# A change to a kernel

A Trainium2 kernel in raw Bass. Each change is traced through the code before it is run; then its result is given, and at the end why.

## The inputs

The reference program's inputs, by name, type and shape:

~~~text
L0_attn_y_all: float32 [8, 2048, 256]
L0_attn_Wq: float32 [256, 256]
L0_attn_bq: float32 [256]
L0_attn_Wk: float32 [256, 256]
L0_attn_bk: float32 [256]
L0_attn_Wv: float32 [256, 256]
L0_attn_bv: float32 [256]
L0_attn_Wo: float32 [256, 256]
L0_attn_bo: float32 [256]
L0_ffn_w_gate: float32 [704, 256]
L0_ffn_w_up: float32 [704, 256]
L0_ffn_w_down: float32 [256, 704]
~~~

## The kernel

This version passes the check below. Parts that the changes do not touch are left out, as marked.

~~~python
import concourse.bass as bass
from concourse import mybir
from contextlib import ExitStack
F32 = mybir.dt.float32
F32R = mybir.dt.float32r
BF16 = mybir.dt.bfloat16
U32 = mybir.dt.uint32
ALU = mybir.AluOpType
ACT = mybir.ActivationFunctionType
AX = mybir.AxisListType
P = 128
BATCH, SEQ, H, INNER = 8, 2048, 256, 704
KH = H // P
TILES = SEQ // P
CHUNK = 4
ROWS = CHUNK * P
CHUNKS = TILES // CHUNK
BLOCK = 16
HALF = INNER // 2
KD = 3
HPAD = KD * P
LAG = 5
QSCALE = 1.0 / 16.0
EPS = 1e-5
SIXTH = 1.0 / 6.0
NUDGE = 1.0 + 2.0 ** -22
MAGIC = 1.5 * 2.0 ** 22
EXPONENT = 0x7F800000
NEG = -1e30
FFN_TILES = 2 * INNER // P
def groups(i):
    return i // CHUNK + 1
PREP_TURNED = 8
PREP_ATTN = PREP_TURNED + 8
PREP_GU = PREP_ATTN + 20
PREP_D = PREP_GU + 10
PREP_ALL = PREP_D + 24
SETUP_BANKS = 4
GROUPS_BEFORE = [sum(groups(j) for j in range(i)) for i in range(TILES + 1)]
def program(nc, y, Wq, bq, Wk, bk, Wv, bv, Wo, bo, wg, wu, wd, out):
    ctx = ExitStack()
    with ctx:
        def sb(name, shape, dt=F32):
            return ctx.enter_context(nc.sbuf_tensor(name, shape, dt))
        def sem(name):
            return ctx.enter_context(nc.semaphore(name))
        wqk_hi, wqk_lo = sb("wqk_hi", [P, KH, H], F32R), sb("wqk_lo", [P, KH, H], F32R)
        wvo_hi, wvo_lo = sb("wvo_hi", [P, KH, H], F32R), sb("wvo_lo", [P, KH, H], F32R)
        wgu_hi, wgu_lo = sb("wgu_hi", [P, KH, 2 * INNER], F32R), sb("wgu_lo", [P, KH, 2 * INNER], F32R)
        wd_hi, wd_lo = sb("wd_hi", [P, 2 * KD, H], F32R), sb("wd_lo", [P, 2 * KD, H], F32R)
        qbias = sb("qbias", [P, KH])
# ... lines 52 to 55 left out
        mask = sb("mask", [P, P], BF16)
        minus_half = sb("minus_half", [P, 1])
        y_in = sb("y_in", [P, 2 * CHUNK, H])
        yT_hi, yT_lo = sb("yT_hi", [P, KH, SEQ], F32R), sb("yT_lo", [P, KH, SEQ], F32R)
# ... lines 60 to 64 left out
        yb = sb("yb", [P, 2, H])
        z1, x1 = sb("z1", [P, H]), sb("x1", [P, 4, H])
        xv, xp = sb("xv", [P, H]), sb("xp", [P, H])
        xq = sb("xq", [P, H])
        xT_hi, xT_lo = sb("xT_hi", [P, H], F32R), sb("xT_lo", [P, H], F32R)
        ffn = sb("ffn", [P, 4, INNER])
        gate, h, hv, hp = (ffn[:, n, :] for n in range(4))
        hq = sb("hq", [P, 2, 2, HPAD])
        hT_hi, hT_lo = sb("hT_hi", [P, 2, HPAD], F32R), sb("hT_lo", [P, 2, HPAD], F32R)
        z2, x2 = sb("z2", [P, H]), sb("x2", [P, 2, H])
        chunk_max = sb("chunk_max", [P, CHUNKS])
        row_shift = sb("row_shift", [P, 2])
        neg_max = sb("neg_max", [P, 1])
        exp_bias = sb("exp_bias", [P, 2])
        row_sum, row_inv = sb("row_sum", [P, 2]), sb("row_inv", [P, 1])
        st1, mv1, ve1, rstd1 = sb("st1", [P, 6]), sb("mv1", [P, 2]), sb("ve1", [P, 1]), sb("rstd1", [P, 1])
        st2, mv2, ve2, rstd2 = sb("st2", [P, 6]), sb("mv2", [P, 2]), sb("ve2", [P, 1]), sb("rstd2", [P, 1])
        xamax, xscale, xdiv, xinv = (sb(n, [P, H // BLOCK]) for n in ("xamax", "xscale", "xdiv", "xinv"))
        hamax, hscale, hdiv, hinv = (sb(n, [P, INNER // BLOCK]) for n in ("hamax", "hscale", "hdiv", "hinv"))
        psS = ctx.enter_context(nc.psum_tensor("psS", [P, CHUNKS * ROWS], F32))
        psA = ctx.enter_context(nc.psum_tensor("psA", [P, ROWS], F32))
        psB = ctx.enter_context(nc.psum_tensor("psB", [P, ROWS], F32))
        psC = ctx.enter_context(nc.psum_tensor("psC", [P, ROWS], F32))
        psO = ctx.enter_context(nc.psum_tensor("psO", [P, ROWS], F32))
# ... lines 89 to 104 left out
        down_done = sem("down_done")
        exp_done = sem("exp_done")
        pT_hi_set = sem("pT_hi_set")
        proj_hi_set = sem("proj_hi_set")
        v_hi_set = sem("v_hi_set")
        yT_hi_set = sem("yT_hi_set")
        xT_hi_set = sem("xT_hi_set")
        hT_hi_set = sem("hT_hi_set")
        silu_done = sem("silu_done")
        max_part = sem("max_part")
        max_merged = sem("max_merged")
        max_done = sem("max_done")
        pT_lo_set = sem("pT_lo_set")
        proj_lo_set = sem("proj_lo_set")
        v_lo_set = sem("v_lo_set")
        yT_lo_set = sem("yT_lo_set")
        xT_lo_set = sem("xT_lo_set")
        hT_lo_set = sem("hT_lo_set")
        h_done = sem("h_done")
        ln1 = sem("ln1")
        x1_done = sem("x1_done")
        x_scale = sem("x_scale")
        x_exponent = sem("x_exponent")
        x_magic = sem("x_magic")
        h_scale = sem("h_scale")
        h_exponent = sem("h_exponent")
        h_magic = sem("h_magic")
# ... lines 132 to 137 left out
        rstd2_set = sem("rstd2_set")
        x_quant = sem("x_quant")
        h_quant = sem("h_quant")
        stored = [sem(f"stored{n}") for n in range(2)]
        block = ctx.enter_context(nc.Block())
# ... lines 143 to 151 left out
        FW = FFN_TILES * H
        DW = KH * INNER
# ... lines 154 to 156 left out
        def setup_bank(n):
            return psS[:, (n % SETUP_BANKS) * ROWS:(n % SETUP_BANKS + 1) * ROWS]
        def score_bank(c):
            return psS[:, c * ROWS:(c + 1) * ROWS]
        value_bank, x_bank = score_bank(2), score_bank(3)
        def gate_bank(a):
            return score_bank(2 * a)
        def up_bank(a):
            return score_bank(2 * a + 1)
        def psAB(g):
            return psB if g % 2 else psA
        def group_width(i, g):
            return min(CHUNK, i + 1 - g * CHUNK) * P
        def blocks(ap, n=BLOCK):
            return ap.rearrange("p (b k) -> p b k", k=n)
        def spread(ap, n):
            return ap.unsqueeze(2).broadcast_to([P, n, BLOCK])
        def turns(i):
            return divmod(i, TILES)
        def after_tile(it, t, each=1, more=0):
            return it * (TILES * each) + (t * each + more)
        def after_group(it, t, g):
            on, i = turns(t)
            return it * GROUPS_BEFORE[TILES] + (on * GROUPS_BEFORE[TILES] + GROUPS_BEFORE[i] + g)
        def after_piece(it, c, more):
            return it * (KH * CHUNKS) + (KH * c + more)
        def wait(eng, semaphore, value):
            if not (isinstance(value, int) and value <= 0):
                eng.wait_ge(semaphore, value)
        def chunk_work(t):
            c, r = t // CHUNK + 1, t % CHUNK
            work = [("pair", 2 * c), ("pair", 2 * c + 1), ("piece", (c, 0)), ("piece", (c, 1))]
            if c % CHUNKS:
                return [work[r]]
            return work if r == CHUNK - 1 else []
        def work_counted(it, kind, which):
            return after_pair(it, which) if kind == "pair" else after_piece(it, which[0], which[1] + 1)
        def work_split(kind):
            return yT_lo_set if kind == "pair" else proj_lo_set
        def pair_cols(pair):
            n = pair % (TILES // 2)
            return slice(n * 2 * P, (n + 1) * 2 * P)
        def after_pair(it, pair):
            return it * (TILES // 2) + pair + 1
        def y_landed(it, t):
            return it * (16 * CHUNKS // 2) + 16 * (t // CHUNK // 2 + 1)
        def piece_dst(piece, q):
            c, m = piece
            return q[:, c % 2, m, :]
# ... lines 206 to 210 left out
        def _(sp):
            def load(batch, c):
                slot = (c % 2) * CHUNK
                sp.dma_start(y_in[:, slot:slot + CHUNK, :], y_v[batch, c % CHUNKS]).then_inc(y_loaded[c % 2], 16)
# ... lines 215 to 225 left out
            gu = blocks(raw_gu, H)
            full, rest = divmod(INNER, P)
            sp.dma_start(gu[:, 0:full, :], wg[0:full * P, :].rearrange("(j p) n -> p j n", p=P)).then_inc(ffn_loaded, 16)
            sp.dma_start(gu[0:rest, full, :], wg[full * P:INNER, :]).then_inc(ffn_loaded, 16)
            sp.dma_start(gu[rest:P, full, :], wu[0:P - rest, :]).then_inc(ffn_loaded, 16)
            sp.dma_start(gu[:, full + 1:FFN_TILES, :],
                         wu[P - rest:INNER, :].rearrange("(j p) n -> p j n", p=P)).then_inc(ffn_loaded, 16)
            sp.wait_ge(prep, PREP_ATTN)
            sp.dma_start(raw_d.rearrange("p (k n) -> p k n", n=INNER),
                         wd.rearrange("(k p) n -> p k n", p=P)).then_inc(ffn_loaded, 16)
            def step(it, t, batches):
                if t % CHUNK == CHUNK - 1:
                    wait(sp, yb_set, after_tile(it, t, more=1))
                    c = t // CHUNK + loads_early
                    on = c // CHUNKS
                    load(batches[on], c)
                if t >= LAG or not isinstance(it, int):
                    wait(sp, x2_done, after_tile(it, t - LAG, more=1))
                    sp.dma_start(out_v[after_tile(it, t - LAG)], x2[:, (t - LAG) % 2, :]).then_inc(stored[(t - LAG) % 2], 16)
            for t in range(LAG):
# ... lines 246 to 256 left out
        def _(pool):
            pool.memset(ident[:, :], 0.0).then_inc(consts_set, 1)
            pool.memset(ident_bf[:, :], 0.0).then_inc(consts_set, 1)
            pool.memset(mask[:, :], 0.0).then_inc(consts_set, 1)
            pool.memset(minus_half[:, :], -0.5).then_inc(consts_set, 1)
            pool.memset(hq[:, :, :, :], 0.0).then_inc(consts_set, 1)
            pool.memset(raw_ones, 1.0).then_inc(consts_set, 1)
# ... lines 264 to 274 left out
            def shift_product(it, t):
                wait(pool, y_loaded[(t // CHUNK) % 2], y_landed(it, t))
                wait(pool, row_shift_set, after_tile(it, t))
                pool.tensor_tensor(y_shift[:, :], y_in[:, t % (2 * CHUNK), :], shift_w[:, :],
                                   ALU.mult).then_inc(y_shift_set, 1)
            shift_product(0, 0)
            def quant_div(done, it, t, out, src, inv, n, scale):
                wait(pool, scale, after_tile(it, t, 4, 4))
                pool.tensor_tensor(blocks(out), blocks(src), spread(inv, n), ALU.mult).then_inc(done, 1)
            def quant_round(done, it, t, v, magic, ready):
                wait(pool, ready, after_tile(it, t, more=1))
                pool.tensor_tensor(v, v, magic, ALU.add).then_inc(done, 1)
                wait(pool, done, after_tile(it, t, 4, 2))
                pool.tensor_tensor(magic, v, magic, ALU.subtract).then_inc(done, 1)
                wait(pool, done, after_tile(it, t, 4, 3))
            def step(it, t):
                if t >= 3:
                    quant_div(h_quant, it, t - 3, hv, h, hinv[:, :], INNER // BLOCK, h_scale)
                if t >= 2:
                    quant_round(x_quant, it, t - 2, xv[:, :], xp[:, :], x_magic)
                    wait(pool, turned_x, after_tile(it, t - 3, more=1))
                    pool.tensor_tensor(blocks(xq[:, :]), blocks(xp[:, :]), spread(xscale[:, :], H // BLOCK),
                                       ALU.mult).then_inc(x_quant, 1)
                wait(pool, y_loaded[(t // CHUNK) % 2], y_landed(it, t))
                if t % CHUNK == CHUNK - 1:
                    wait(pool, turned_y, after_pair(it, 2 * (t // CHUNK) + 1))
                wait(pool, ln1, after_tile(it, t - 2, 5, 2))
                pool.tensor_tensor(yb[:, t % 2, :], y_in[:, t % (2 * CHUNK), :], vbias[:, :], ALU.add).then_inc(yb_set, 1)
                shift_product(it, t + 1)
                if t >= 5:
                    wait(pool, ln2, after_tile(it, t - 5, 4, 4))
                    pool.tensor_tensor(rstd2[:, :], ve2[:, :], minus_half[:, :], ALU.pow).then_inc(rstd2_set, 1)
                if t >= 3:
                    quant_round(h_quant, it, t - 3, hv, hp, h_magic)
                    wait(pool, turned_h, after_tile(it, t - 5, 2, 2))
                    pool.tensor_tensor(
                        hq[:, (t - 3) % 2, :, 0:HALF].rearrange("p a (b k) -> p a b k", k=BLOCK),
                        hp.rearrange("p (a b k) -> p a b k", a=2, k=BLOCK),
                        hscale[:, :].rearrange("p (a b) -> p a b", a=2).unsqueeze(3)
                        .broadcast_to([P, 2, HALF // BLOCK, BLOCK]),
                        ALU.mult).then_inc(h_quant, 1)
                if t >= 1:
                    wait(pool, ln1, after_tile(it, t - 1, 5, 5))
                    pool.tensor_tensor(rstd1[:, :], ve1[:, :], minus_half[:, :], ALU.pow).then_inc(rstd1_set, 1)
                    quant_div(x_quant, it, t - 1, xv[:, :], x1[:, (t - 1) % 4, :], xinv[:, :], H // BLOCK, x_scale)
            for t in range(LAG):
                step(0, t)
            with pool.Fori(0, BATCH) as it:
                for t in range(LAG, LAG + TILES):
                    step(it, t)
        @block.scalar
        def _(act):
            def copy_work(it, kind, which):
                if kind == "pair":
                    wait(act, turned_y, work_counted(it, kind, which))
                    act.activation(yT_hi[:, :, pair_cols(which)], psC[:, :].rearrange("p (k n) -> p k n", k=KH),
                                   ACT.Copy).then_inc(yT_hi_set, 1)
                else:
                    wait(act, proj_done, work_counted(it, kind, which))
                    act.activation(piece_dst(which, qT_hi), psC[:, :], ACT.Identity,
                                   bias=qbias[:, which[1]:which[1] + 1]).then_inc(proj_hi_set, 1)
            def sum_shift(it, t):
                wait(act, y_shift_set, after_tile(it, t, more=1))
                act.activation(y_shift[:, :], y_shift[:, :], ACT.Identity, bias=shift_b[:, :],
                               accum_out=row_shift[:, t % 2:t % 2 + 1]).then_inc(row_shift_set, 1)
            act.wait_ge(prep, PREP_ATTN)
            for work in first_work:
                copy_work(0, *work)
            sum_shift(0, 0)
            def step(it, t):
                on, i = turns(t)
                n = groups(turns(t - 1)[1]) if t >= 1 else 0
                def copy_p(g):
                    if g < n:
                        wait(act, turned_p, after_group(it, t - 1, g + 1))
                        wait(act, pv_group, after_group(it, t - 1, g - 1))
                        slot = (GROUPS_BEFORE[turns(t - 1)[1]] + g) % 2
                        w = group_width(turns(t - 1)[1], g)
                        act.activation(pT_hi[:, slot, 0:w], psAB(g)[:, 0:w], ACT.Copy).then_inc(pT_hi_set, 1)
                def copy_h(a):
                    wait(act, turned_h, after_tile(it, t - 4, 2, a + 1))
                    ps = psA if a == 0 else psB
                    act.activation(hT_hi[:, a, :], ps[:, 0:HPAD], ACT.Copy).then_inc(hT_hi_set, 1)
                def silu(a):
                    wait(act, gate_done, after_tile(it, t - 2, 2, a + 1))
                    wait(act, h_done, after_tile(it, t - 3, 2, a + 1))
                    act.activation(gate[:, a * HALF:(a + 1) * HALF], gate_bank(a)[:, 0:HALF],
                                   ACT.Silu).then_inc(silu_done, 1)
                copy_p(0)
                wait(act, max_done, after_tile(it, t, more=1))
                wait(act, turned_p, after_group(it, t - 1, 0))
                act.activation(probs[:, t % 2, 0:(i + 1) * P], psS[:, 0:(i + 1) * P], ACT.Exp,
                               bias=exp_bias[:, t % 2:t % 2 + 1],
                               accum_out=row_sum[:, t % 2:t % 2 + 1]).then_inc(exp_done, 1)
                work = chunk_work(t)
                for n_work in range(CHUNK):
                    if n_work < len(work):
                        copy_work(it, *work[n_work])
                    if n_work < CHUNK - 1:
                        copy_p(n_work + 1)
                wait(act, v_done, after_tile(it, t, more=1))
                act.activation(v_hi[:, i, :], value_bank[:, 0:H], ACT.Copy).then_inc(v_hi_set, 1)
                if t >= 2:
                    wait(act, turned_x, after_tile(it, t - 2, more=1))
                    act.activation(xT_hi[:, :], x_bank[:, 0:H], ACT.Copy).then_inc(xT_hi_set, 1)
                sum_shift(it, t + 1)
                if t >= 4:
                    copy_h(0)
                    copy_h(1)
                if t >= 2:
                    silu(0)
                    silu(1)
            act.wait_ge(prep, PREP_ALL)
            for t in range(LAG):
                step(0, t)
            with act.Fori(0, BATCH) as it:
                for t in range(LAG, LAG + TILES):
                    step(it, t)
        @block.vector
        def _(dve):
            count = [0]
            def link(ins):
                count[0] += 1
                ins.then_inc(prep, 1)
                dve.wait_ge(prep, count[0])
            def split(hi, lo, src):
                link(dve.tensor_copy(hi, src))
                link(dve.tensor_tensor(lo, src, hi.bitcast(F32), ALU.subtract))
            def quantise(w):
                n = DW // BLOCK
                am, sc, dv, iv = (s[:, 0:n] for s in (wamax, wscale, wdiv, winv))
                link(dve.tensor_reduce(am, blocks(w), AX.X, ALU.max, apply_absolute_value=True))
# ... lines 407 to 437 left out
            def rest_of_work(it, kind, which):
                if kind == "pair":
                    wait(dve, yT_hi_set, work_counted(it, kind, which))
                    dve.tensor_tensor(yT_lo[:, :, pair_cols(which)], psC[:, :].rearrange("p (k n) -> p k n", k=KH),
                                      yT_hi[:, :, pair_cols(which)].bitcast(F32), ALU.subtract).then_inc(yT_lo_set, 1)
                else:
                    wait(dve, proj_hi_set, work_counted(it, kind, which))
                    dve.scalar_tensor_tensor(out=piece_dst(which, qT_lo), in0=psC[:, :],
                                             scalar=qbias[:, which[1]:which[1] + 1],
                                             in1=piece_dst(which, qT_hi).bitcast(F32), op0=ALU.add,
                                             op1=ALU.subtract).then_inc(proj_lo_set, 1)
# ... lines 449 to 463 left out
            for j in range(2 * KD):
                dve.wait_ge(prep_pe, 3 + 3 * KH + j)
                rows = P if j % KD < KD - 1 else HALF - (KD - 1) * P
                split(wd_hi[0:rows, j, :], wd_lo[0:rows, j, :], setup_bank(3 * KH + j)[0:rows, 0:H])
            assert count[0] == PREP_ALL
            def step(it, t):
                on, i = turns(t)
                n = groups(turns(t - 1)[1]) if t >= 1 else 0
                def rest_of_p(g):
                    if g < n:
                        wait(dve, pT_hi_set, after_group(it, t - 1, g + 1))
                        slot = (GROUPS_BEFORE[turns(t - 1)[1]] + g) % 2
                        w = group_width(turns(t - 1)[1], g)
                        dve.tensor_tensor(pT_lo[:, slot, 0:w], psAB(g)[:, 0:w], pT_hi[:, slot, 0:w].bitcast(F32),
                                          ALU.subtract).then_inc(pT_lo_set, 1)
                def rest_of_h(a):
                    wait(dve, hT_hi_set, after_tile(it, t - 4, 2, a + 1))
                    ps = psA if a == 0 else psB
                    dve.tensor_tensor(hT_lo[:, a, :], ps[:, 0:HPAD], hT_hi[:, a, :].bitcast(F32),
                                      ALU.subtract).then_inc(hT_lo_set, 1)
                def gated(tile, a):
                    wait(dve, silu_done, after_tile(it, tile, 2, a + 1))
                    wait(dve, up_done, after_tile(it, tile, 2, a + 1))
                    wait(dve, h_quant, after_tile(it, tile - 1, 4, 1))
                    dve.tensor_tensor(h[:, a * HALF:(a + 1) * HALF], gate[:, a * HALF:(a + 1) * HALF],
                                      up_bank(a)[:, 0:HALF], ALU.mult).then_inc(h_done, 1)
                def block_max(done, src, amax):
                    dve.tensor_reduce(amax, blocks(src), AX.X, ALU.max, apply_absolute_value=True).then_inc(done, 1)
                def block_scale(done, tile, amax, scale, div, inv):
                    wait(dve, done, after_tile(it, tile, 4, 1))
                    dve.tensor_scalar(scale, amax, SIXTH, 1e-12, ALU.mult, ALU.max).then_inc(done, 1)
                    wait(dve, done, after_tile(it, tile, 4, 2))
                    dve.tensor_scalar(div, scale, NUDGE, None, ALU.mult).then_inc(done, 1)
                    wait(dve, done, after_tile(it, tile, 4, 3))
                    dve.reciprocal(inv, div).then_inc(done, 1)
                def exponents(done, quant, tile, v, magic):
                    wait(dve, quant, after_tile(it, tile, 4, 1))
                    dve.tensor_scalar(magic.bitcast(U32), v.bitcast(U32), EXPONENT, None,
                                      ALU.bitwise_and).then_inc(done, 1)
                def magics(done, exponent, tile, magic):
                    wait(dve, exponent, after_tile(it, tile, more=1))
                    dve.tensor_scalar(magic, magic, MAGIC, MAGIC, ALU.mult, ALU.max).then_inc(done, 1)
                def h_max():
                    if t >= 3:
                        wait(dve, h_done, after_tile(it, t - 3, 2, 2))
                        block_max(h_scale, h, hamax[:, :])
                def h_scales():
                    if t >= 3:
                        wait(dve, h_quant, after_tile(it, t - 4, 4, 4))
                        block_scale(h_scale, t - 3, hamax[:, :], hscale[:, :], hdiv[:, :], hinv[:, :])
                def second_norm():
                    if t >= 5:
                        wait(dve, down_done, after_tile(it, t - 5, more=1))
                        dve.tensor_tensor(z2[:, :], psO[:, 0:H], x1[:, (t - 5) % 4, :], ALU.add).then_inc(ln2, 1)
                        wait(dve, ln2, after_tile(it, t - 5, 4, 1))
                        dve.bn_stats(st2[:, :], z2[:, :]).then_inc(ln2, 1)
                        wait(dve, ln2, after_tile(it, t - 5, 4, 2))
                if t >= 3:
                    gated(t - 3, 1)
                between = [second_norm, h_max, h_scales]
                for c in range(groups(i)):
                    wait(dve, scores_done, after_group(it, t, c + 1))
                    lo, hi = c * ROWS, min((c + 1) * ROWS, (i + 1) * P)
                    dve.tensor_reduce(chunk_max[:, c:c + 1], psS[:, lo:hi], AX.X, ALU.max).then_inc(max_part, 1)
                    if c < groups(i) - 1:
                        between.pop(0)()
                wait(dve, max_part, after_group(it, t, groups(i)))
                dve.tensor_reduce(neg_max[:, :], chunk_max[:, 0:groups(i)], AX.X, ALU.max,
                                  negate=True).then_inc(max_merged, 1)
                wait(dve, max_merged, after_tile(it, t, more=1))
                wait(dve, row_shift_set, after_tile(it, t, more=1))
                shift = row_shift[:, t % 2:t % 2 + 1]
                dve.tensor_scalar(exp_bias[:, t % 2:t % 2 + 1], neg_max[:, :], shift, shift,
                                  ALU.subtract, ALU.add).then_inc(max_done, 1)
                rest_of_p(0)
                for part in between:
                    part()
                if t >= 2:
                    exponents(x_exponent, x_quant, t - 2, xv[:, :], xp[:, :])
                if t >= 5:
                    dve.bn_aggr(mv2[:, :], st2[:, :]).then_inc(ln2, 1)
                if t >= 2:
                    magics(x_magic, x_exponent, t - 2, xp[:, :])
                if t >= 5:
                    wait(dve, ln2, after_tile(it, t - 5, 4, 3))
                    dve.tensor_scalar(ve2[:, :], mv2[:, 1:2], EPS, None, ALU.add).then_inc(ln2, 1)
                work = chunk_work(t)
                for n_work in range(CHUNK):
                    if n_work < len(work):
                        rest_of_work(it, *work[n_work])
                    if n_work < CHUNK - 1:
                        rest_of_p(n_work + 1)
                    if t >= 3 and n_work == 0:
                        exponents(h_exponent, h_quant, t - 3, hv, hp)
                    if t >= 3 and n_work == 1:
                        magics(h_magic, h_exponent, t - 3, hp)
                wait(dve, v_hi_set, after_tile(it, t, more=1))
                dve.tensor_tensor(v_lo[:, i, :], value_bank[:, 0:H], v_hi[:, i, :].bitcast(F32),
                                  ALU.subtract).then_inc(v_lo_set, 1)
                if t >= 2:
                    wait(dve, xT_hi_set, after_tile(it, t - 2, more=1))
                    dve.tensor_tensor(xT_lo[:, :], x_bank[:, 0:H], xT_hi[:, :].bitcast(F32),
                                      ALU.subtract).then_inc(xT_lo_set, 1)
                if t >= 1:
                    wait(dve, exp_done, after_tile(it, t - 1, more=1))
                    dve.reciprocal(row_inv[:, :], row_sum[:, (t - 1) % 2:(t - 1) % 2 + 1]).then_inc(ln1, 1)
                if t >= 5:
                    wait(dve, rstd2_set, after_tile(it, t - 5, more=1))
                    wait(dve, stored[(t - 5) % 2], it * (16 * TILES // 2) + 16 * ((t - 5) // 2 + 1))
                    dve.tensor_scalar(x2[:, (t - 5) % 2, :], z2[:, :], mv2[:, 0:1], rstd2[:, :],
# ... lines 574 to 576 left out
                if t >= 1:
                    wait(dve, pv_group, after_group(it, t, 0))
                    wait(dve, yb_set, after_tile(it, t - 1, more=1))
                    wait(dve, ln1, after_tile(it, t - 1, 5, 1))
                    dve.scalar_tensor_tensor(out=z1[:, :], in0=psO[:, 0:H], scalar=row_inv[:, :],
# ... lines 582 to 584 left out
                if t >= 1:
                    wait(dve, ln1, after_tile(it, t - 1, 5, 2))
                    dve.bn_stats(st1[:, :], z1[:, :]).then_inc(ln1, 1)
                    wait(dve, ln1, after_tile(it, t - 1, 5, 3))
                if t >= 2:
                    gated(t - 2, 0)
                if t >= 1:
                    dve.bn_aggr(mv1[:, :], st1[:, :]).then_inc(ln1, 1)
                    wait(dve, ln1, after_tile(it, t - 1, 5, 4))
                    dve.tensor_scalar(ve1[:, :], mv1[:, 1:2], EPS, None, ALU.add).then_inc(ln1, 1)
                    wait(dve, rstd1_set, after_tile(it, t - 1, more=1))
                    dve.tensor_scalar(x1[:, (t - 1) % 4, :], z1[:, :], mv1[:, 0:1], rstd1[:, :],
                                      ALU.subtract, ALU.mult).then_inc(x1_done, 1)
                    wait(dve, x1_done, after_tile(it, t - 1, more=1))
                    block_max(x_scale, x1[:, (t - 1) % 4, :], xamax[:, :])
                    wait(dve, x_quant, after_tile(it, t - 2, 4, 4))
                    block_scale(x_scale, t - 1, xamax[:, :], xscale[:, :], xdiv[:, :], xinv[:, :])
            for t in range(LAG):
                step(0, t)
            with dve.Fori(0, BATCH) as it:
                for t in range(LAG, LAG + TILES):
                    step(it, t)
        @block.tensor
        def _(pe):
            def three(dst, a_hi, a_lo, b_hi, b_lo, first, last):
                pe.matmul(dst, a_hi, b_hi, start=first, stop=False)
                pe.matmul(dst, a_hi, b_lo, start=False, stop=False)
                return pe.matmul(dst, a_lo, b_hi, start=False, stop=last)
# ... lines 613 to 621 left out
            def product(dst, a, b, extra=None):
                for k in range(KH):
                    mm = pe.matmul(dst, a(k), b(k), start=(k == 0), stop=(k == KH - 1 and extra is None))
                if extra is not None:
                    mm = pe.matmul(dst, *extra, start=False, stop=True)
                return mm
            def rows_of(w, k):
                return w[:, k * H:(k + 1) * H]
            def block_of(w, k, m):
                return w[:, k * H + m * P:k * H + (m + 1) * P]
            def spread_of(b, k):
                return b[:, k * P:(k + 1) * P]
# ... lines 634 to 645 left out
            def do_work(it, kind, which):
                if kind == "pair":
                    wait(pe, y_loaded[(which // 2) % 2], y_landed(it, 2 * which))
                    for k in range(KH):
                        for j in range(2):
                            mm = pe.transpose(psC[:, (2 * k + j) * P:(2 * k + j + 1) * P],
                                              y_in[:, which % 4 * 2 + j, k * P:(k + 1) * P], ident[:, :])
                    mm.then_inc(turned_y, 1)
                else:
                    c, m = which
                    wait(pe, yT_lo_set, after_pair(it, 2 * c + 1))
                    cols = slice(c % CHUNKS * ROWS, (c % CHUNKS + 1) * ROWS)
                    for k in range(KH):
                        mm = three(psC[:, :], wqk_hi[:, k, m * P:(m + 1) * P], wqk_lo[:, k, m * P:(m + 1) * P],
                                   yT_hi[:, k, cols], yT_lo[:, k, cols], k == 0, k == KH - 1)
                    mm.then_inc(proj_done, 1)
# ... lines 662 to 685 left out
            def step(it, t):
                on, i = turns(t)
                tp = t - 1
                n = groups(turns(tp)[1]) if t >= 1 else 0
                ip = turns(tp)[1]
                def scores():
                    wait(pe, proj_lo_set, after_piece(it, t // CHUNK, KH))
                    q = slice((i % CHUNK) * P, (i % CHUNK + 1) * P)
                    par = (t // CHUNK) % 2
                    for c in range(groups(i)):
                        if t >= 3:
                            wait(pe, h_done if c % 2 else silu_done, after_tile(it, t - 3, 2, c // 2 + 1))
                        elif c == 0:
                            wait(pe, exp_done, after_tile(it, t - 1, more=1))
                        lo, hi = c * ROWS, min((c + 1) * ROWS, (i + 1) * P)
                        diagonal = c == groups(i) - 1
                        for k in range(KH):
                            mm = three(psS[:, lo:hi], qT_hi[:, par, k, q], qT_lo[:, par, k, q],
                                       yT_hi[:, k, lo:hi], yT_lo[:, k, lo:hi], k == 0, k == KH - 1 and not diagonal)
                        if diagonal:
                            mm = pe.matmul(psS[:, hi - P:hi], ident_bf[:, :], mask[:, :], start=False, stop=True)
                        mm.then_inc(scores_done, 1)
                def turn_p(g, freed):
                    if g < n:
                        if g == 0:
                            wait(pe, exp_done, after_tile(it, tp, more=1))
                        wait(pe, *freed)
                        for j in range(g * CHUNK, min((g + 1) * CHUNK, ip + 1)):
                            mm = pe.transpose(psAB(g)[:, (j % CHUNK) * P:(j % CHUNK + 1) * P],
                                              probs[:, tp % 2, j * P:(j + 1) * P], ident[:, :])
                        mm.then_inc(turned_p, 1)
                def with_v(g):
                    if 0 <= g < n:
                        wait(pe, pT_lo_set, after_group(it, tp, g + 1))
                        if g == 0:
                            wait(pe, v_lo_set, after_tile(it, tp, more=1))
                            if t >= 5:
                                wait(pe, ln2, after_tile(it, t - 5, 4, 1))
                            else:
                                wait(pe, ln1, after_tile(it, t - 2, 5, 2))
                        slot = (GROUPS_BEFORE[ip] + g) % 2
                        for j in range(g * CHUNK, min((g + 1) * CHUNK, ip + 1)):
                            cols = slice((j % CHUNK) * P, (j % CHUNK + 1) * P)
                            mm = three(psO[:, 0:H], pT_hi[:, slot, cols], pT_lo[:, slot, cols],
                                       v_hi[:, j, :], v_lo[:, j, :], j == 0, j == ip)
                        mm.then_inc(pv_group, 1)
                def turn_h(a):
                    ps = psA if a == 0 else psB
                    for j in range(KD):
                        mm = pe.transpose(ps[:, j * P:(j + 1) * P],
                                          hq[:, t % 2, a, j * P:(j + 1) * P], ident[:, :])
                    mm.then_inc(turned_h, 1)
                def half(dst, col):
                    for k in range(KH):
                        ks = slice(k * P, (k + 1) * P)
                        mm = three(dst[:, 0:HALF], xT_hi[:, ks], xT_lo[:, ks],
                                   wgu_hi[:, k, col:col + HALF], wgu_lo[:, k, col:col + HALF], k == 0, k == KH - 1)
                    return mm
                scores()
                before = pT_lo_set, after_group(it, t - 1, 0)
                last_a = (hT_lo_set, after_tile(it, t - 5, 2, 1)) if t >= 5 else before
                last_b = (hT_lo_set, after_tile(it, t - 5, 2, 2)) if t >= 5 else before
                turn_p(0, last_a)
                work = chunk_work(t)
                def next_chunk(m):
                    if m < len(work):
                        if m > 0:
                            wait(pe, work_split(work[m - 1][0]), work_counted(it, *work[m - 1]))
                        elif t > 0 and chunk_work(t - 1):
                            wait(pe, work_split(chunk_work(t - 1)[-1][0]), work_counted(it, *chunk_work(t - 1)[-1]))
                        do_work(it, *work[m])
                next_chunk(0)
                turn_p(1, last_b)
                if n > 1:
                    with_v(0)
                next_chunk(1)
                turn_p(2, (pT_lo_set, after_group(it, tp, 1)))
                if n > 2:
                    with_v(1)
                next_chunk(2)
                turn_p(3, (pT_lo_set, after_group(it, tp, 2)))
                if n > 3:
                    with_v(2)
                next_chunk(3)
                wait(pe, exp_done, after_tile(it, t, more=1))
                wait(pe, silu_done, after_tile(it, t - 3, 2, 2))
                for k in range(KH):
                    cols = slice(i * P, (i + 1) * P)
                    mm = three(value_bank[:, 0:H], yT_hi[:, k, cols], yT_lo[:, k, cols],
                               wvo_hi[:, k, :], wvo_lo[:, k, :], k == 0, k == KH - 1)
                mm.then_inc(v_done, 1)
                if t >= 2:
                    wait(pe, x_quant, after_tile(it, t - 2, 4, 4))
                    wait(pe, h_done, after_tile(it, t - 3, 2, 2))
                    for k in range(KH):
                        mm = pe.transpose(x_bank[:, k * P:(k + 1) * P], xq[:, k * P:(k + 1) * P], ident[:, :])
                    mm.then_inc(turned_x, 1)
                with_v(n - 1)
                if t >= 4:
                    wait(pe, h_quant, after_tile(it, t - 4, 4, 4))
                    wait(pe, pT_lo_set, after_group(it, t, 0))
                    turn_h(0)
                    turn_h(1)
                if t >= 2:
                    wait(pe, xT_lo_set, after_tile(it, t - 2, more=1))
                    half(gate_bank(0), 0).then_inc(gate_done, 1)
                    half(up_bank(0), INNER).then_inc(up_done, 1)
                    wait(pe, v_lo_set, after_tile(it, t, more=1))
                    half(gate_bank(1), HALF).then_inc(gate_done, 1)
                    half(up_bank(1), INNER + HALF).then_inc(up_done, 1)
                if t >= 4:
                    wait(pe, hT_lo_set, after_tile(it, t - 4, 2, 2))
# ... lines 798 to 810 left out
_INS = ["L0_attn_y_all", "L0_attn_Wq", "L0_attn_bq", "L0_attn_Wk", "L0_attn_bk", "L0_attn_Wv", "L0_attn_bv",
        "L0_attn_Wo", "L0_attn_bo", "L0_ffn_w_gate", "L0_ffn_w_up", "L0_ffn_w_down"]
def kernel(**inputs):
# ... lines 814 to 820 left out
    for name in _INS:
        a = _np.ascontiguousarray(inputs[name])
        arrays[f"in_{name}"] = a
        args.append(nc.dram_tensor(f"in_{name}", a.shape, _mybir.dt.from_np(a.dtype), kind="ExternalInput").ap())
    args.append(nc.dram_tensor("out_0", (BATCH, SEQ, H), F32, kind="ExternalOutput").ap())
# ... lines 826 to 829 left out
~~~

## The check

Each version is built for the chip and then run in the instruction-level simulator with its race detector on. The run must end, and the outputs must be finite and agree with the reference within bounds. A version can fail by a data race, a semaphore race, a deadlock, NaN or inf, wrong values, a read of memory that it has not written, or a refusal by the build. The simulator fills memory that was never written with NaN and refuses most reads of bytes that still belong to an earlier tile.

## Change 1, to the kernel above

~~~diff
--- before.py
+++ after.py
@@ -73,6 +73,7 @@
         hT_hi, hT_lo = sb("hT_hi", [P, 2, HPAD], F32R), sb("hT_lo", [P, 2, HPAD], F32R)
         z2, x2 = sb("z2", [P, H]), sb("x2", [P, 2, H])
         chunk_max = sb("chunk_max", [P, CHUNKS])
+        table_probe = sb("table_probe", [P, 1])
         row_shift = sb("row_shift", [P, 2])
         neg_max = sb("neg_max", [P, 1])
         exp_bias = sb("exp_bias", [P, 2])
@@ -278,8 +279,8 @@
                 pool.tensor_tensor(y_shift[:, :], y_in[:, t % (2 * CHUNK), :], shift_w[:, :],
                                    ALU.mult).then_inc(y_shift_set, 1)
             shift_product(0, 0)
-            def quant_div(done, it, t, out, src, inv, n, scale):
-                wait(pool, scale, after_tile(it, t, 4, 4))
+            def quant_div(done, it, t, out, src, inv, n, scale, each):
+                wait(pool, scale, after_tile(it, t, each, each))
                 pool.tensor_tensor(blocks(out), blocks(src), spread(inv, n), ALU.mult).then_inc(done, 1)
             def quant_round(done, it, t, v, magic, ready):
                 wait(pool, ready, after_tile(it, t, more=1))
@@ -288,8 +289,6 @@
                 pool.tensor_tensor(magic, v, magic, ALU.subtract).then_inc(done, 1)
                 wait(pool, done, after_tile(it, t, 4, 3))
             def step(it, t):
-                if t >= 3:
-                    quant_div(h_quant, it, t - 3, hv, h, hinv[:, :], INNER // BLOCK, h_scale)
                 if t >= 2:
                     quant_round(x_quant, it, t - 2, xv[:, :], xp[:, :], x_magic)
                     wait(pool, turned_x, after_tile(it, t - 3, more=1))
@@ -301,6 +300,8 @@
                 wait(pool, ln1, after_tile(it, t - 2, 5, 2))
                 pool.tensor_tensor(yb[:, t % 2, :], y_in[:, t % (2 * CHUNK), :], vbias[:, :], ALU.add).then_inc(yb_set, 1)
                 shift_product(it, t + 1)
+                if t >= 3:
+                    quant_div(h_quant, it, t - 3, hv, h, hinv[:, :], INNER // BLOCK, h_scale, 5)
                 if t >= 5:
                     wait(pool, ln2, after_tile(it, t - 5, 4, 4))
                     pool.tensor_tensor(rstd2[:, :], ve2[:, :], minus_half[:, :], ALU.pow).then_inc(rstd2_set, 1)
@@ -316,7 +317,7 @@
                 if t >= 1:
                     wait(pool, ln1, after_tile(it, t - 1, 5, 5))
                     pool.tensor_tensor(rstd1[:, :], ve1[:, :], minus_half[:, :], ALU.pow).then_inc(rstd1_set, 1)
-                    quant_div(x_quant, it, t - 1, xv[:, :], x1[:, (t - 1) % 4, :], xinv[:, :], H // BLOCK, x_scale)
+                    quant_div(x_quant, it, t - 1, xv[:, :], x1[:, (t - 1) % 4, :], xinv[:, :], H // BLOCK, x_scale, 4)
             for t in range(LAG):
                 step(0, t)
             with pool.Fori(0, BATCH) as it:
@@ -361,6 +362,7 @@
                     act.activation(gate[:, a * HALF:(a + 1) * HALF], gate_bank(a)[:, 0:HALF],
                                    ACT.Silu).then_inc(silu_done, 1)
                 copy_p(0)
+                copy_p(1)
                 wait(act, max_done, after_tile(it, t, more=1))
                 wait(act, turned_p, after_group(it, t - 1, 0))
                 act.activation(probs[:, t % 2, 0:(i + 1) * P], psS[:, 0:(i + 1) * P], ACT.Exp,
@@ -370,8 +372,8 @@
                 for n_work in range(CHUNK):
                     if n_work < len(work):
                         copy_work(it, *work[n_work])
-                    if n_work < CHUNK - 1:
-                        copy_p(n_work + 1)
+                    if n_work < CHUNK - 2:
+                        copy_p(n_work + 2)
                 wait(act, v_done, after_tile(it, t, more=1))
                 act.activation(v_hi[:, i, :], value_bank[:, 0:H], ACT.Copy).then_inc(v_hi_set, 1)
                 if t >= 2:
@@ -384,6 +386,7 @@
                 if t >= 2:
                     silu(0)
                     silu(1)
+                    act.activation(table_probe[:, :], minus_half[:, :], ACT.Exp)
             act.wait_ge(prep, PREP_ALL)
             for t in range(LAG):
                 step(0, t)
@@ -489,12 +492,12 @@
                                       up_bank(a)[:, 0:HALF], ALU.mult).then_inc(h_done, 1)
                 def block_max(done, src, amax):
                     dve.tensor_reduce(amax, blocks(src), AX.X, ALU.max, apply_absolute_value=True).then_inc(done, 1)
-                def block_scale(done, tile, amax, scale, div, inv):
-                    wait(dve, done, after_tile(it, tile, 4, 1))
+                def block_scale(done, tile, each, amax, scale, div, inv):
+                    wait(dve, done, after_tile(it, tile, each, each - 3))
                     dve.tensor_scalar(scale, amax, SIXTH, 1e-12, ALU.mult, ALU.max).then_inc(done, 1)
-                    wait(dve, done, after_tile(it, tile, 4, 2))
+                    wait(dve, done, after_tile(it, tile, each, each - 2))
                     dve.tensor_scalar(div, scale, NUDGE, None, ALU.mult).then_inc(done, 1)
-                    wait(dve, done, after_tile(it, tile, 4, 3))
+                    wait(dve, done, after_tile(it, tile, each, each - 1))
                     dve.reciprocal(inv, div).then_inc(done, 1)
                 def exponents(done, quant, tile, v, magic):
                     wait(dve, quant, after_tile(it, tile, 4, 1))
@@ -503,14 +506,10 @@
                 def magics(done, exponent, tile, magic):
                     wait(dve, exponent, after_tile(it, tile, more=1))
                     dve.tensor_scalar(magic, magic, MAGIC, MAGIC, ALU.mult, ALU.max).then_inc(done, 1)
-                def h_max():
-                    if t >= 3:
-                        wait(dve, h_done, after_tile(it, t - 3, 2, 2))
-                        block_max(h_scale, h, hamax[:, :])
-                def h_scales():
-                    if t >= 3:
-                        wait(dve, h_quant, after_tile(it, t - 4, 4, 4))
-                        block_scale(h_scale, t - 3, hamax[:, :], hscale[:, :], hdiv[:, :], hinv[:, :])
+                def h_max(tile, a):
+                    wait(dve, h_done, after_tile(it, tile, 2, a + 1))
+                    n = HALF // BLOCK
+                    block_max(h_scale, h[:, a * HALF:(a + 1) * HALF], hamax[:, a * n:(a + 1) * n])
                 def second_norm():
                     if t >= 5:
                         wait(dve, down_done, after_tile(it, t - 5, more=1))
@@ -520,13 +519,22 @@
                         wait(dve, ln2, after_tile(it, t - 5, 4, 2))
                 if t >= 3:
                     gated(t - 3, 1)
-                between = [second_norm, h_max, h_scales]
+                if t >= 2:
+                    exponents(x_exponent, x_quant, t - 2, xv[:, :], xp[:, :])
+                if t >= 3:
+                    h_max(t - 3, 1)
+                if t >= 2:
+                    magics(x_magic, x_exponent, t - 2, xp[:, :])
+                if t >= 3:
+                    wait(dve, h_quant, after_tile(it, t - 4, 4, 4))
+                    block_scale(h_scale, t - 3, 5, hamax[:, :], hscale[:, :], hdiv[:, :], hinv[:, :])
+                between = [second_norm]
                 for c in range(groups(i)):
                     wait(dve, scores_done, after_group(it, t, c + 1))
                     lo, hi = c * ROWS, min((c + 1) * ROWS, (i + 1) * P)
                     dve.tensor_reduce(chunk_max[:, c:c + 1], psS[:, lo:hi], AX.X, ALU.max).then_inc(max_part, 1)
-                    if c < groups(i) - 1:
-                        between.pop(0)()
+                    if c < groups(i) - 1 and between:
+                        between.pop()()
                 wait(dve, max_part, after_group(it, t, groups(i)))
                 dve.tensor_reduce(neg_max[:, :], chunk_max[:, 0:groups(i)], AX.X, ALU.max,
                                   negate=True).then_inc(max_merged, 1)
@@ -535,24 +543,20 @@
                 shift = row_shift[:, t % 2:t % 2 + 1]
                 dve.tensor_scalar(exp_bias[:, t % 2:t % 2 + 1], neg_max[:, :], shift, shift,
                                   ALU.subtract, ALU.add).then_inc(max_done, 1)
-                rest_of_p(0)
                 for part in between:
                     part()
-                if t >= 2:
-                    exponents(x_exponent, x_quant, t - 2, xv[:, :], xp[:, :])
+                rest_of_p(0)
+                rest_of_p(1)
                 if t >= 5:
                     dve.bn_aggr(mv2[:, :], st2[:, :]).then_inc(ln2, 1)
-                if t >= 2:
-                    magics(x_magic, x_exponent, t - 2, xp[:, :])
-                if t >= 5:
                     wait(dve, ln2, after_tile(it, t - 5, 4, 3))
                     dve.tensor_scalar(ve2[:, :], mv2[:, 1:2], EPS, None, ALU.add).then_inc(ln2, 1)
                 work = chunk_work(t)
                 for n_work in range(CHUNK):
                     if n_work < len(work):
                         rest_of_work(it, *work[n_work])
-                    if n_work < CHUNK - 1:
-                        rest_of_p(n_work + 1)
+                    if n_work < CHUNK - 2:
+                        rest_of_p(n_work + 2)
                     if t >= 3 and n_work == 0:
                         exponents(h_exponent, h_quant, t - 3, hv, hp)
                     if t >= 3 and n_work == 1:
@@ -588,6 +592,7 @@
                     wait(dve, ln1, after_tile(it, t - 1, 5, 3))
                 if t >= 2:
                     gated(t - 2, 0)
+                    h_max(t - 2, 0)
                 if t >= 1:
                     dve.bn_aggr(mv1[:, :], st1[:, :]).then_inc(ln1, 1)
                     wait(dve, ln1, after_tile(it, t - 1, 5, 4))
@@ -598,7 +603,7 @@
                     wait(dve, x1_done, after_tile(it, t - 1, more=1))
                     block_max(x_scale, x1[:, (t - 1) % 4, :], xamax[:, :])
                     wait(dve, x_quant, after_tile(it, t - 2, 4, 4))
-                    block_scale(x_scale, t - 1, xamax[:, :], xscale[:, :], xdiv[:, :], xinv[:, :])
+                    block_scale(x_scale, t - 1, 4, xamax[:, :], xscale[:, :], xdiv[:, :], xinv[:, :])
             for t in range(LAG):
                 step(0, t)
             with dve.Fori(0, BATCH) as it:
@@ -754,8 +759,8 @@
                         elif t > 0 and chunk_work(t - 1):
                             wait(pe, work_split(chunk_work(t - 1)[-1][0]), work_counted(it, *chunk_work(t - 1)[-1]))
                         do_work(it, *work[m])
+                turn_p(1, last_b)
                 next_chunk(0)
-                turn_p(1, last_b)
                 if n > 1:
                     with_v(0)
                 next_chunk(1)
@@ -767,8 +772,12 @@
                 if n > 3:
                     with_v(2)
                 next_chunk(3)
-                wait(pe, exp_done, after_tile(it, t, more=1))
-                wait(pe, silu_done, after_tile(it, t - 3, 2, 2))
+                if groups(i) > 2:
+                    wait(pe, exp_done, after_tile(it, t, more=1))
+                if t >= 3:
+                    wait(pe, silu_done, after_tile(it, t - 3, 2, 2))
+                else:
+                    wait(pe, v_lo_set, after_tile(it, t - 1, more=1))
                 for k in range(KH):
                     cols = slice(i * P, (i + 1) * P)
                     mm = three(value_bank[:, 0:H], yT_hi[:, k, cols], yT_lo[:, k, cols],
@@ -788,6 +797,7 @@
                     turn_h(1)
                 if t >= 2:
                     wait(pe, xT_lo_set, after_tile(it, t - 2, more=1))
+                    wait(pe, exp_done, after_tile(it, t, more=1))
                     half(gate_bank(0), 0).then_inc(gate_done, 1)
                     half(up_bank(0), INNER).then_inc(up_done, 1)
                     wait(pe, v_lo_set, after_tile(it, t, more=1))
~~~

### Trace

1. Hunks, in order.
 - New SBUF `table_probe` [P,1].
 - Pool: `quant_div` gains `each`. The h division moves from the top of the step to after `shift_product`.
 - ACT: `copy_p(1)` joins `copy_p(0)` before Exp. Later copies shift to `n_work + 2`. A probe Exp follows the silus.
 - DVE: `block_scale` gains `each`. `h_max` is split by half, raising `h_scale` to 5 per tile. x exponents/magics, `h_max(t-3,1)` and the h scales move before the score maxima. `second_norm` stays alone in `between`. `rest_of_p(0)`, `(1)` follow it. `h_max(t-2,0)` is added after `gated(t-2,0)`.
 - PE: `turn_p(1)` moves before `next_chunk(0)`. The `exp_done` wait before the value product is conditional, and for t<3 `silu_done` becomes `v_lo_set`. An `exp_done` wait is added before `half(gate_bank(0), 0)`.

2. `h_scale` counts. At step t, DVE issues `h_max(t-3,1)`, scale, div, reciprocal, then `h_max(t-2,0)` late. For tile 0: step 2 gives 1; step 3 gives 2, 3, 4, 5; then `h_max(1,0)` gives 6. The waits are `each-3`=2, `each-2`=3, `each-1`=4, and Pool waits for 5. For tile 10 they are 52, 53, 54 and 55. In batch `it` the base is 80·it. All increments come from DVE, and each value names one point.

3. Is `hamax` or `h` overwritten too early? HALF/BLOCK = 22, so the halves are 0:22 and 22:44. `h_max(t-2,0)` rewrites 0:22 after the scale of t-3 read it; the wait on `each-2` proved that read complete. The first max reads `h` after `h_done` 2(t-2)+1, the second after 2(t-3)+2, matching the order of `gated`. `gated(t-2,0)` overwrites h half 0 only after `h_quant` 4(t-3)+1, Pool's division of both halves, which itself waited for both maxima. `hscale` and `hinv` are rewritten after `h_quant` (t-4,4,4), which is still waited for; at t=3 it is 0 and skipped.

4. Does the moved Pool division starve DVE? DVE's h exponents need `h_quant` 4(t-3)+1. Pool first needs `x_magic` for t-2, which DVE now issues before the maxima; `turned_x` t-3 and `ln1` t-2, from step t-1; and `row_shift_set` t+1, from ACT's step t-1. At t=15 it also needs `turned_y` for pair 7, made at t=9. None needs DVE's h exponents of step t. The second `h_quant` user, `gated(t-2,0)`, is later still.

5. Do DVE's early waits form a cycle with the scores? `x_quant` 4(t-2)+1 comes from the end of Pool's step t-1. `h_quant` (t-4,4,4) comes from the same step, needing `h_magic` of DVE's step t-1 and `turned_h` of t-6. `h_done` for t-3 is incremented by the `gated` just above. All come before the score maxima of step t. `xp` is rewritten after the count that follows Pool's xq multiply, so that WAR closes too.

6. The new p order, run at t=15 with n=4 and four works.
 - PE: scores, T0, T1, W0, V0, W1, T2, V1, W2, T3, V2, W3.
 - ACT: p0, p1, Exp, W0, p2, W1, p3, W2, W3.
 - DVE: maxima, p0, p1, W0, p2, W1, p3, W2, W3.

 ACT p2 needs T2 and V0. T2 follows PE W1, which needs only the split of W0. PE W2 needs the split of W1, which needs p2 and hence T2, already issued. ACT p3 needs T3, behind PE W2, and V1, which needs `pT_lo_set` of g=1. PE W3 needs W2's split, after p3. V2 needs p2. No cycle. Copies 0..3 are all covered: 0 and 1 early, 2 and 3 at `n_work` 0 and 1.

7. Slots and banks for p1. `copy_p(1)` waits for `pv_group` at GROUPS_BEFORE+0, so every product of tile t-2 is finished and its slot is free. `turn_p(1)` writes psB after `hT_lo_set` (t-5,2,2), from DVE step t-1; at t=5, the first with n=2, that is 2. Psb's earlier p readers are covered by `turn_h`'s wait on `pT_lo_set`. Exp now waits on T1, which depends on nothing of Exp(t).

8. `second_norm` before `rest_of_p`: it needs `down_done` t-5, from PE step t-1, so nothing in step t is required. `with_v(0)` waits for `ln2` (t-5,4,1), which DVE reaches. With groups 1 it runs in the trailing loop; otherwise it is popped once and the `and between` guard prevents a second pop. `bn_aggr` still follows the `ln2` wait for 2.

9. Removed `exp_done` wait: can the value product hit a bank that Exp reads? `value_bank` is bank 2 and `x_bank` bank 3. Exp(t) reads columns below (i+1)·128. For i=7 that is 1024, banks 0 and 1 only; for i=8, groups is 3 and the wait stays. At t=16 (i=0) Exp(15) read all banks, but `turn_p(0)` waited for `exp_done` of 15. Bank 2's silu read of t-3 is guarded by `silu_done`, and its v reads by PE's earlier `v_lo_set` wait in step t-1; t=1,2 use the new `else`. Bank 3 is guarded by `h_done` (t-3,2,2), or unused by scores at t=2. Gate and up of half 0 write banks 0 and 1, now after `exp_done` t. The Trainium skill's PSUM page makes same-bank access by two engines within a quadrant an error; different banks are clean, so Exp on banks 0/1 beside PE on bank 2 is allowed.

10. t=0: `v_lo_set` is 0 and skipped, so bank 2 follows setup directly. The last wd splits read `setup_bank(10)` and `(11)`, banks 2 and 3. Formerly `exp_done` 0 implied PREP_ALL. PE's prep waits between setup and step 0 are in left-out lines. The printed scores write bank 0 at t=0 with no `exp_done` wait, while wd split 8 also read bank 0, so some prep wait must stand there; whether it reaches PREP_ALL is unseen. This stays a residual risk, with no fault shown.

11. v_hi slot reuse with Exp not waited: at t=16 ACT writes `v_hi[:,0]` after `v_done`, which PE issues after `with_v(0)` of tile 15. The skill's tensor page says matmuls complete in program order, so that read is over.

12. The probe: an Exp on [P,1] fp32 in SBUF is legal and gives about 0.61. Is `minus_half` written before the read? Silu at t=2 needs `gate_done` 1, from `xT_lo_set`, from `x_quant`, issued by Pool after its own pow of tile 0 read `minus_half`. The chain covers the memset. `table_probe` has one writer, ACT, no reader and no increment. Successive writes are a step apart on a queue that the skill calls strict FIFO, with many cross-engine waits between. It costs 4 bytes per partition.

13. Weighing. Counts, banks, slots and the interleaving at t=15 all close. The riskiest new access is the value product into bank 2 beside Exp, closed by the `exp_done` wait under `if groups(i) > 2`; `wait(pe, exp_done, after_tile(it, t, more=1))` before the gate product closes gate and up of half 0 on banks 0 and 1. What remains is the unseen t=0 prep wait and the detector's view of the uncounted probe. The forecast is a pass.

Verdict before the run: it passes the check (chance of passing: 82 in 100).

### Result

The version passed the check.

## Why change 1 passed

A near version failed with a data race:

~~~text
PsumBankConflict: PSUM bank conflict (core 0): PE WRITE(psS) and the earlier DVE READ(psS) both use PSUM bank 2, partitions 0-31, and nothing orders them: the earlier instruction is DVE instruction #79 and engine PE is only synchronized with DVE instructions through #78.
Prior Instruction I-2046 : DVE TensorTensor wait:S[v_hi_set]>=1 out=[dt.float32r@v_lo_set:[[4096, 128], [1, 256]]] in=[dt.float32@psS_set+1024:[[2048, 128], [1, 256]], dt.float32@v_hi_set:[[4096, 128], [1, 256]]] op=AluOpType.subtract  update:S[v_lo_set]++1
[cut]
~~~

From that version to this one:

~~~diff
--- before.py
+++ after.py
@@ -775,5 +775,8 @@
                 if groups(i) > 2:
                     wait(pe, exp_done, after_tile(it, t, more=1))
-                wait(pe, silu_done, after_tile(it, t - 3, 2, 2))
+                if t >= 3:
+                    wait(pe, silu_done, after_tile(it, t - 3, 2, 2))
+                else:
+                    wait(pe, v_lo_set, after_tile(it, t - 1, more=1))
                 for k in range(KH):
                     cols = slice(i * P, (i + 1) * P)
~~~

The easiest break was bank 2 at the start of the run. The original unconditional `wait(pe, exp_done, after_tile(it, t, more=1))` also protected it indirectly: Exp(t) waits for `max_done`, which DVE issues after the previous tile's `v_lo` subtract. The change keeps that wait only under `if groups(i) > 2`, so for small `i` the link is gone.

From t=3 on, PE waited in step t-1 for `v_lo_set` of that tile before `half(gate_bank(1), HALF)`, so DVE's read of `value_bank` is over. At t=1 and t=2 no such gate product precedes, and the `silu_done` value is -2 and 0, which `wait` skips.

The near version has only that skipped wait. Its message names DVE's subtract with `S[v_hi_set]>=1`, tile 0, reading bank 2. The message gives the other side only as `PE WRITE(psS)`, without its instruction; it is likely the value product of t=1, since PE is synchronized only through DVE #78 and the read is #79. The near version at t=2 looks open too (not run).

The differing `else` waits for `v_lo_set` 1 at t=1 and 2 at t=2, the read's own increment. The rule, two engines on one PSUM bank and quadrant must be ordered, is in the message and in the Trainium skill's PSUM page.

On a chip. No chip run of this version is shown, and a pass in the simulator leaves that open.

The trace in hindsight. The forecast was right. Step 9 decided it: it named bank 2, the `v_lo_set` wait of step t-1, and "t=1,2 use the new `else`", the line that the near run shows to be needed. It did not say that the old `exp_done` wait had carried this order through `max_done`. The recounts hold: `h_scale` 52 to 55 for tile 10, 80 per batch, 22 blocks per half, n=4 at t=15. Step 10 rested on left-out lines for PE's prep wait before t=0; the pass settles that doubt for the simulator, as it does step 13's doubt about the uncounted probe.

To carry over. When a wait on one semaphore is made conditional or removed, list the other engines' reads that it ordered indirectly. Then compute the value of each remaining wait for the first trips, where a value of zero or less is skipped.
